# A change to a kernel

A Trainium2 kernel in raw Bass for eight cores. Each change is traced through the code before it is run; then its result is given, and at the end why.

## The inputs

From the reference program:

~~~python
kernel_name = 'mk_seq_preln_d1_jaxref_1024_0b9fb0'
def setup_inputs(seed: int = 0):
    np.random.seed(seed)
    _w = jnp.asarray
    def _L0_attn_setup():
        import jax, jax.numpy as jnp
        import numpy as np
        D_MODEL = 1024
        NUM_HEADS = 16
        HEAD_DIM = D_MODEL // NUM_HEADS
        BATCH = 4
        SEQ = 2048
        def circulant(x, c, b):
            d = c.shape[0]
            y = jnp.fft.irfft(jnp.fft.rfft(x, axis=-1) * jnp.fft.rfft(c), n=d, axis=-1)
            return y + b
        key = jax.random.key(seed)
        ks = jax.random.split(key, 9)
        scale = 1.0 / np.sqrt(D_MODEL)
        inp = {'x': jax.random.normal(ks[0], (BATCH, SEQ, D_MODEL), dtype=jnp.float32), 'wq_c': jax.random.normal(ks[1], (D_MODEL,), dtype=jnp.float32) * scale, 'wq_b': jnp.zeros((D_MODEL,), dtype=jnp.float32), 'wk_c': jax.random.normal(ks[2], (D_MODEL,), dtype=jnp.float32) * scale, 'wk_b': jnp.zeros((D_MODEL,), dtype=jnp.float32), 'wv_c': jax.random.normal(ks[3], (D_MODEL,), dtype=jnp.float32) * scale, 'wv_b': jnp.zeros((D_MODEL,), dtype=jnp.float32), 'wo_c': jax.random.normal(ks[4], (D_MODEL,), dtype=jnp.float32) * scale, 'wo_b': jnp.zeros((D_MODEL,), dtype=jnp.float32)}
        return inp
    _L0_attn_in = _L0_attn_setup()
    def _L0_ffn_setup():
        import jax, jax.numpy as jnp
        import numpy as np
        B, S, D = (1, 2048, 1024)
        E, K, F = (8, 2, 1408)
        NS = 2
        SCALE = 2.5
        def _swiglu_mlp(x, wg, wu, wd):
            return jax.nn.silu(x @ wg) * (x @ wu) @ wd
        key = jax.random.key(seed)
        ks = jax.random.split(key, 8)
        s = 0.02
        return {'hidden_states': jax.random.normal(ks[0], (B, S, D), jnp.float32), 'gate_w': jax.random.normal(ks[1], (E, D), jnp.float32) * s, 'w_gate': jax.random.normal(ks[2], (E, D, F), jnp.float32) * s, 'w_up': jax.random.normal(ks[3], (E, D, F), jnp.float32) * s, 'w_down': jax.random.normal(ks[4], (E, F, D), jnp.float32) * s, 'sw_gate': jax.random.normal(ks[5], (D, F * NS), jnp.float32) * s, 'sw_up': jax.random.normal(ks[6], (D, F * NS), jnp.float32) * s, 'sw_down': jax.random.normal(ks[7], (F * NS, D), jnp.float32) * s}
    _L0_ffn_in = _L0_ffn_setup()
    _d = {
        "L0_attn_x": _L0_attn_in["x"],
        "L0_attn_wq_c": _L0_attn_in["wq_c"],
        "L0_attn_wq_b": _L0_attn_in["wq_b"],
        "L0_attn_wk_c": _L0_attn_in["wk_c"],
        "L0_attn_wk_b": _L0_attn_in["wk_b"],
        "L0_attn_wv_c": _L0_attn_in["wv_c"],
        "L0_attn_wv_b": _L0_attn_in["wv_b"],
        "L0_attn_wo_c": _L0_attn_in["wo_c"],
        "L0_attn_wo_b": _L0_attn_in["wo_b"],
        "L0_ffn_gate_w": _L0_ffn_in["gate_w"],
        "L0_ffn_w_gate": _L0_ffn_in["w_gate"],
        "L0_ffn_w_up": _L0_ffn_in["w_up"],
        "L0_ffn_w_down": _L0_ffn_in["w_down"],
        "L0_ffn_sw_gate": _L0_ffn_in["sw_gate"],
        "L0_ffn_sw_up": _L0_ffn_in["sw_up"],
        "L0_ffn_sw_down": _L0_ffn_in["sw_down"],
    }
    _x0 = _d["L0_attn_x"]
    _d["L0_attn_x"] = jax.random.normal(jax.random.fold_in(jax.random.key(seed), 1), (4, 4096, 1024), dtype=_x0.dtype)
    del _x0
    return _d
~~~

## The kernel

This version passes the check below. Parts that the changes do not touch are left out, as marked.

~~~python
import numpy as np
import ml_dtypes
from contextlib import ExitStack
import concourse.bass as bass
import concourse.mybir as mybir
from concourse.bass_utils import run_bass_kernel_spmd
F32 = mybir.dt.float32
BF16 = mybir.dt.bfloat16
U32 = mybir.dt.uint32
I32 = mybir.dt.int32
AF = mybir.ActivationFunctionType
ALU = mybir.AluOpType
AX = mybir.AxisListType
SEQ, OWN, D = 4096, 2048, 1024
NDT = 8
NH, HD, NPAIR = 16, 64, 8
NTF, NTO = 32, 16
NCH = 4
# ... lines 19 to 25 stand in the diff
NT = (2 * OWN + E * (TS - 1)) // TS
TPE = OWN // TS
TILE = [i // 2 + (i % 2) * ((NT + 1) // 2) for i in range(NT)]
GU_CUT = [(0, 4), (4, 4), (8, 3)]
# ... lines 30 to 48 stand in the diff
            yield "out", tt, half, 8, 4
# ... lines 50 to 68 left out
FILL = list(fill_jobs())
# ... lines 70 to 72 left out
def fill_value(cc, kind, a=0, b=0):
    return NFILL * cc + FILL_NO[kind, a, b] + 1
def slot_value(cc, kind, a=0, b=0):
    return NPJ + fill_value(cc, kind, a, b)
def paced(costs, units, first, last):
    upto, m, spent, total = [], 0, 0, sum(costs)
    for u in range(units):
        while m < len(costs) and spent < total * (u + 1 - first) / (last - first):
            spent += costs[m]
# ... lines 82 to 90 stand in the diff
    for i, (_, _, _, n, _) in enumerate(FILL):
        steps += [(i, k) for k in range(n) if lo <= at + k < hi]
        at += n
# ... lines 94 to 97 left out
FILL_ENDS = [[FILL[i] for i in ends] for _, ends in FILL_AT]
# ... lines 99 to 117 stand in the diff
    gwT = nc.dram_tensor("gwT", [D, E], F32, kind="ExternalInput").ap()
    wgu = [nc.dram_tensor(f"wgu{k}", [E * 128, 2 * NDT * n * 128], F32, kind="ExternalInput").ap()
           for k, (f0, n) in enumerate(GU_CUT)]
    wdn = [nc.dram_tensor(f"wdn{k}", [E * 128, n * D], F32, kind="ExternalInput").ap()
           for k, (f0, n) in enumerate(DN_CUT)]
    swgu_f = nc.dram_tensor("swgu", [NFS, 128, 2 * NDT * 128], F32, kind="ExternalInput").ap()
    swdn_f = nc.dram_tensor("swdn", [4, 128, NFS * 256], F32, kind="ExternalInput").ap()
    swgu = nc.dram_tensor("swgub", [NFS, 128, 2 * NDT * 128], BF16, kind="Internal").ap()
    swdn = nc.dram_tensor("swdnb", [4, 128, NFS * 256], BF16, kind="Internal").ap()
    kd = nc.dram_tensor("kd", [NPAIR, 128, SEQ], BF16, kind="Internal").ap()
    vd = nc.dram_tensor("vd", [NPAIR, 128, 32 * 130], BF16, kind="Internal").ap()
    qd = nc.dram_tensor("qd", [NPAIR, 128, OWN], BF16, kind="Internal").ap()
    out = nc.dram_tensor("out", [OWN, D], F32, kind="ExternalOutput").ap()
    xs = nc.dram_tensor("xs", [E * OWN, DW], BF16, kind="Internal").ap()
    xr = xf.rearrange("(t p) d -> t p d", p=128)
    outr = out.rearrange("(t p) d -> t p d", p=128)
    with ExitStack() as ctx:
        En = ctx.enter_context
        def sem(name):
            return En(nc.semaphore(name))
        consts = En(nc.sbuf_tensor("consts", [128, 8], F32))
        C_EPS = consts[:, 0:1]
        C_NHALF = consts[:, 1:2]
# ... lines 141 to 146 stand in the diff
        gw_sb = En(nc.sbuf_tensor("gw_sb", [128, NDT, E], BF16))
        mv1 = En(nc.sbuf_tensor("mv1", [128, NTF, 2], F32))
# ... lines 149 to 171 left out
        mask = En(nc.sbuf_tensor("mask", [128, NTO, E], BF16))
        cum = En(nc.sbuf_tensor("cum", [128, NTO + 1, E], BF16))
# ... lines 174 to 182 left out
        st6 = En(nc.sbuf_tensor("st6", [128, 4, 12], F32))
# ... lines 184 to 187 left out
        spot = (nc.sbuf_base + 63) // 64 * 64
        def place(name, shape, dt):
            nonlocal spot
            t = nc.alloc_sbuf_tensor_at(name, shape, dt, offset=spot)
            size = 4 if dt == F32 else 2
            for n in shape[1:]:
                size *= n
# ... lines 195 to 205 stand in the diff
        xnT = place("xnT", [128, NDT, SEQ], BF16)
        cqp = [place(f"cqp{i}", [128, NDT, 128], BF16) for i in range(2)]
        ckp = [place(f"ckp{i}", [128, NDT, 128], BF16) for i in range(2)]
# ... lines 209 to 218 stand in the diff
        xn2r = place("xn2r", [128, 4, DW], BF16)
        xn2T = place("xn2T", [128, NDT, 512], BF16)
# ... lines 221 to 225 left out
        sst_at = spot
        sst = [place(f"sst{i}", [128, 2, 256], F32) for i in range(4)]
# ... lines 228 to 233 stand in the diff
        for k, (f0, n) in enumerate(GU_CUT):
            egu[0].append(place(f"egu0{k}", [128, 2, NDT, n * 128], BF16))
# ... lines 236 to 238 left out
        spot = core_end
# ... lines 240 to 251 left out
        psS = [En(nc.psum_tensor(f"psS{i}", [128, 1024], F32)) for i in range(2)]
        psO = En(nc.psum_tensor("psO", [128, 1024], F32))
        psP = [En(nc.psum_tensor(f"psP{i}", [128, 512], F32)) for i in range(2)]
# ... lines 255 to 261 stand in the diff
        bias_in, gw_in = sem("bias_in"), sem("gw_in")
        xa_in = [sem(f"xa_in{i}") for i in range(3)]
# ... lines 264 to 279 stand in the diff
        logit_ok, exp_ok, mask_ok = sem("logit_ok"), sem("exp_ok"), sem("mask_ok")
        pos_ok, w_ok, sc_st, xs_zero = sem("pos_ok"), sem("w_ok"), sem("sc_st"), sem("xs_zero")
        swg_in = [sem(f"swg_in{i}") for i in range(NSWG)]
        swd_in = [sem(f"swd_in{i}") for i in range(2)]
        th_ok = sem("th_ok")
        acc_st = sem("acc_st")
        sst_st = [sem(f"sst_st{i}") for i in range(4)]
        tab_ok, row_ok = sem("tab_ok"), sem("row_ok")
        egu_in = [[sem(f"egu_in{b}{k}") for k in range(len(GU_CUT))] for b in range(2)]
        edn_in = [[sem(f"edn_in{b}{k}") for k in range(len(DN_CUT))] for b in range(2)]
        xg_in = [sem(f"xg_in{s}") for s in range(NXG)]
        xtr, xe_ev = sem("xtr"), sem("xe_ev")
        g_mm, u_mm, g_silu, prod_ev = sem("g_mm"), sem("u_mm"), sem("g_silu"), sem("prod_ev")
        down, y_ev = sem("down"), sem("y_ev")
        y_st = [sem(f"y_st{i}") for i in range(NY)]
        NZERO = E * OWN // 1024
# ... lines 296 to 298 left out
        def _(e):
            e.memset(consts[:, 0:1], EPS)
# ... lines 301 to 317 stand in the diff
            e.wait_ge(set_up, 2)
            e.affine_select(out=identB[:], in_=identB[:], compare_op=ALU.not_equal, fill=1.0,
# ... lines 320 to 328 stand in the diff
            for i in range(E):
# ... lines 330 to 336 left out
            for T in range(NTO):
                e.memset(tokf[:, T:T + 1], float(128 * T))
# ... lines 339 to 351 stand in the diff
                e.wait_ge(x_in, 16 * (cc + 1))
                for tt in range(4):
                    e.tensor_tensor(x1c[:, tt, :], x1c[:, tt, :], bo_sb[:], ALU.add).then_inc(bo_add, 1)
            def scatter(cc):
                e.wait_ge(pos_ok, cc + 1)
                e.wait_ge(w_ok, 2 * cc + 2)
                if cc == 0:
                    e.wait_ge(xs_zero, 16 * NZERO)
                for tt in range(4):
                    for k in range(2):
# ... lines 362 to 367 stand in the diff
                scatter(cc)
                add_bo(cc + 1)
                for q in range(4):
                    for pr in range(2):
                        k = 2 * q + pr
                        e.wait_ge(slot_ev, slot_value(cc, "down", q, pr))
                        if k == 0:
                            e.wait_ge(acc_st, 16 * (cc + 1))
                        e.dma_start(out=outr[4 * cc + 2 * pr:4 * cc + 2 * pr + 2, :, 256 * q:256 * q + 256].rearrange("t p d -> p t d"),
                                    in_=sst[k % 4][:], accum_op=ALU.add).then_inc(sst_st[k % 4], 16)
# ... lines 378 to 453 left out
            for i in range(NY):
# ... lines 455 to 480 stand in the diff
                            ).then_inc(kv_in[b], 16)
            def load_x(cc):
# ... lines 483 to 502 stand in the diff
                    e.dma_start(out=outr[4 * cc:4 * cc + 4].rearrange("t p d -> p t d"), in_=x1c[:]).then_inc(acc_st, 16)
                if kind == "wts" and cc < LAST:
                    e.wait_ge(norm2, 4 * (cc + 1))
                    e.wait_ge(acc_st, 16 * (cc + 1))
# ... lines 507 to 527 stand in the diff
            for kind, a, b, _, _ in FILL:
                after_job(LAST, kind, a, b)
            e.wait_ge(slot_ev, slot_value(LAST, "down", 3, 1))
            e.dma_start(out=outr[4 * LAST:4 * LAST + 4].rearrange("t p d -> p t d"), in_=x1c[:]).then_inc(acc_st, 16)
            e.wait_ge(acc_st, 16 * NCH)
        @blk.tensor
        def _(e):
            free_at = [None, None]
            begun = 0
            def take_bank():
# ... lines 538 to 540 left out
                    e.wait_ge(*free_at[b])
# ... lines 542 to 591 stand in the diff
            project_group(NG - 1)
            def values(u):
                n, kt = u // 32, u % 32
# ... lines 595 to 597 left out
                for h in range(2):
# ... lines 599 to 605 stand in the diff
                b = begun % 2
                e.wait_ge(o_rows, n + 1)
                e.wait_ge(*free_at[b])
                for qb in range(4):
                    ins = e.transpose(psPb[b][:, 128 * qb:128 * qb + 128], orow[:, n % 2, qb, :], identB[:])
                ins.then_inc(turned, 1)
                free_at[b] = (turn_ev, n + 1)
            def fill_step(cc, i, k):
                nonlocal bank
                kind, a, b, steps, _ = FILL[i]
                if kind not in BANKED:
                    return
                if k == 0:
                    if kind == "out" and a == 0 and b == 0:
                        if cc == 0:
                            e.wait_ge(co_in, 16)
                        e.wait_ge(turn_ev, NPAIR * (cc + 1))
                    if kind == "turn":
                        e.wait_ge(norm2, 4 * cc + a + 1)
                    if kind == "logit" or (kind == "gate" and a == 0):
                        e.wait_ge(slot_ev, slot_value(cc, "turn", 3, 0))
                        if cc == 0:
# ... lines 628 to 634 stand in the diff
                    if kind == "down":
# ... lines 636 to 639 left out
                if kind == "out":
                    q0 = a * 128
                    ins = e.matmul(ps[:], outT[cc % 2][:, k, q0:q0 + 128], co_sb[:, k, b * 512:(b + 1) * 512],
# ... lines 643 to 659 left out
                elif kind in ("gate", "up"):
                    ins = e.matmul(ps[:], swg[(NFS * cc + a) % NSWG][:, 1 if kind == "up" else 0, k, :], xn2T[:, k, :],
                                   start=(k == 0), stop=(k == 7))
                else:
                    tt, f = k // NFS, k % NFS
                    if a == 0 and b == 0 and tt == 0:
                        e.wait_ge(slot_ev, slot_value(cc, "up", f))
                    q0 = (2 * b + tt) * 128
                    ins = e.matmul(ps[:, tt * 256:tt * 256 + 256], sprod[:, f, q0:q0 + 128],
                                   swd[(4 * cc + a) % 2][:, f, :], start=(f == 0), stop=(f == NFS - 1))
                if k == steps - 1:
# ... lines 671 to 683 stand in the diff
                        e.wait_ge(ex, u - 1)
                    for h in range(2):
                        rows = slice(64 * h, 64 * (h + 1))
                        ins = e.matmul(psS[u % 2][:, 512 * h:512 * h + 512],
                                       KTp[b][rows, kt * 128:(kt + 1) * 128], QTp[b][rows, qsl],
                                       start=True, stop=True, tile_position=(64 * h, 0))
# ... lines 690 to 698 stand in the diff
                            fill_step(c - 1, i, k)
                    if kt == TURN_AT and n >= 1:
# ... lines 701 to 721 left out
            for i in range(NT):
# ... lines 723 to 748 left out
                for s in range(NSUB):
                    for half in range(2):
# ... lines 751 to 753 left out
                        for f in range(NFT):
                            k = 0 if f < DN_CUT[1][0] else 1
                            ins = e.matmul(psD[n % 2], eprod[b][:, f, s * 128:(s + 1) * 128],
                                           edn[b][k][:, f - DN_CUT[k][0], half * 512:(half + 1) * 512],
                                           start=(f == 0), stop=(f == NFT - 1))
                        ins.then_inc(down, 1)
        @blk.scalar
        def _(e):
# ... lines 762 to 768 stand in the diff
                e.wait_ge(var1, 4 * (g + 1))
# ... lines 770 to 822 left out
        def _(e):
            nstep = 0
            def step(ins):
                nonlocal nstep
                nstep += 1
                ins.then_inc(vstep, 1)
                e.wait_ge(vstep, nstep)
# ... lines 830 to 866 stand in the diff
                for t in range(4 * g, 4 * g + 4):
                    for half in range(2):
                        ins = e.bn_stats(st6[:, t % 4, 6 * half:6 * half + 6],
# ... lines 870 to 886 stand in the diff
                e.wait_ge(o_inv, n + 1)
# ... lines 888 to 891 left out
                e.tensor_tensor(orow[:, n % 2].rearrange("p q (h d) -> p h q d", d=64), o, r,
                                ALU.mult).then_inc(o_rows, 1)
# ... lines 894 to 1066 left out
            def after_job(cc, kind, a, b):
# ... lines 1068 to 1121 left out
                elif kind == "down":
                    k = 2 * a + b
                    if cc == LAST:
                        x1 = x1c[:, 2 * b:2 * b + 2, 256 * a:256 * a + 256]
                        e.tensor_tensor(x1, x1, ps[:].rearrange("p (t d) -> p t d", d=256), ALU.add).then_inc(slot_ev, 1)
                    else:
                        if cc or k >= 4:
                            e.wait_ge(sst_st[k % 4], 16 * (2 * cc + k // 4))
                        e.tensor_copy(sst[k % 4][:], ps[:].rearrange("p (t d) -> p t d", d=256)).then_inc(slot_ev, 1)
                if kind in ("gate", "up"):
# ... lines 1132 to 1144 stand in the diff
                            after_job(c - 1, kind, a, b)
                    if kt == TURN_AT and n >= 1:
# ... lines 1147 to 1170 left out
            for i in range(NT):
# ... lines 1172 to 1182 left out
                for s in range(NSUB):
# ... lines 1184 to 1186 left out
                    elif r == 4:
                        e.wait_ge(acc_st, 16 * NCH)
                    for half in range(2):
                        n = 2 * r + half
                        e.wait_ge(down, n + 1)
                        e.tensor_scalar(yst[r % NY][:, half * 512:(half + 1) * 512], psD[n % 2],
                                        wrow[:, r % NXG:r % NXG + 1], None, ALU.mult).then_inc(y_ev, 1)
    return nc
def _circulant(c):
# ... lines 1196 to 1203 stand in the diff
    both = both.reshape(both.shape[:-2] + (NDT, 128, n * 128))
    both = np.moveaxis(both, -2, -4)
    return np.ascontiguousarray(both.reshape(both.shape[:-4] + (128, 2 * NDT * n * 128)))
def make_inputs(inputs):
    x = np.ascontiguousarray(np.asarray(inputs["L0_attn_x"], np.float32))
# ... lines 1209 to 1218 stand in the diff
            axis=1)),
        "bo": np.ascontiguousarray(np.broadcast_to(np.asarray(inputs["L0_attn_wo_b"], np.float32), (128, D))),
# ... lines 1221 to 1250 left out
~~~

## The check

Each version is built for the chip and then run in the instruction-level simulator with its race detector on. The run must end, and the outputs must be finite and agree with the reference within bounds. A version can fail by a data race, a semaphore race, a deadlock, NaN or inf, wrong values, a read of memory that it has not written, or a refusal by the build. The simulator fills memory that was never written with NaN and refuses most reads of bytes that still belong to an earlier tile. The race detector takes semaphore waits and drains, with what follows from them, as order. Queue order serves between TensorE's matmuls and transposes, except in the row-tile case below; on another engine it does not order a compute instruction's write after an earlier compute instruction's read, whatever the distance. It also counts as data races, when nothing orders them, two engines on one PSUM bank and 32-partition quadrant, reads included; two matmuls from different row tiles of one tiling mode into one bank and quadrant; and two Pool instructions in which different Q7 cores both read or both write the same 16 partitions, the cores being counted from each operand's start partition. A wait on an engine's compute instruction covers its earlier compute instructions. Most reads of SBUF or PSUM bytes last written under another tensor's name are refused, padding included.

## Change 1, to the kernel above

~~~diff
--- before.py
+++ after.py
@@ -19,7 +19,8 @@
 E, F, FS = 8, 1408, 2816
 NFT, NFS = 11, 22
 EPS = 1e-5
-PJOBS = 44
+NCP = NPAIR // 2
+PJOBS = 40
 NG = 8
 TS = 256
 NSUB = TS // 128
@@ -30,19 +31,22 @@
 DN_CUT = [(0, 6), (6, 5)]
 NSTEP = NPAIR * NCH
 NUNIT = 32 * NSTEP
-NPJ = PJOBS * NPAIR
+NPJ = PJOBS * NCP
 TURN_AT = 6
 NY = 6
+NCAST = 14
 NXG = 8
 DW = D + 32
 NSWG = 5
 def proj_order():
     for g in range(NG):
         if g < NCH:
-            yield g
-        yield 4 + g
-        yield from range(12 + 4 * g, 16 + 4 * g)
+            yield from (2 * g, 2 * g + 1)
+        yield from (8 + 2 * g, 9 + 2 * g)
+        yield from (24 + 2 * g, 25 + 2 * g)
 PROJ = list(proj_order())
+PROJ_AT = [(i, k) for i, j in enumerate(PROJ) for k in range(8 if j < 24 else 16)]
+PROJ_ENDS = [at for at, (i, k) in enumerate(PROJ_AT) if at + 1 == len(PROJ_AT) or PROJ_AT[at + 1][0] != i]
 def fill_jobs():
     for tt in range(4):
         for half in range(2):
@@ -82,9 +86,11 @@
             m += 1
         upto.append(m)
     return upto
-PROJ_UPTO = paced([4 if j < 12 else 1 for j in PROJ for _ in range(8)], 32, 0, 32)
+PROJ_UPTO = paced([2 if PROJ[i] < 24 else 1 for i, _ in PROJ_AT], 64, 0, 64)
+PROJ_BEGUN = [PROJ_AT[m - 1][0] + 1 for m in PROJ_UPTO]
+PROJ_ENDED = [sum(at < m for at in PROJ_ENDS) for m in PROJ_UPTO]
 FILL_UPTO = paced([c for _, _, _, n, c in FILL for _ in range(n)], 256, TURN_AT + 2, 250)
-assert PROJ_UPTO[-1] == 8 * PJOBS and FILL_UPTO[-1] == sum(j[3] for j in FILL)
+assert PROJ_UPTO[-1] == len(PROJ_AT) and FILL_UPTO[-1] == sum(j[3] for j in FILL)
 def fill_at(u):
     lo, hi = FILL_UPTO[u - 1] if u else 0, FILL_UPTO[u]
     steps, ends, at = [], [], 0
@@ -99,19 +105,19 @@
 def banks_begun(n, kt):
     c, p = n // NPAIR, n % NPAIR
     if c == 0:
-        return min(NPJ, PJOBS * (p + 1) + -(-PROJ_UPTO[kt] // 8))
+        return min(NPJ, PJOBS * (p // 2 + 1) + PROJ_BEGUN[32 * (p % 2) + kt])
     at, begun = 0, 0
     for kind, _, _, k, _ in FILL:
         if kind in BANKED and at < FILL_UPTO[32 * p + kt]:
             begun += 1
         at += k
     return NPJ + NFILL * (c - 1) + begun
+def kv_set(n):
+    return n % 4 if n < NPAIR else n % 2
 def build_program():
     nc = bass.Bass("TRN2", target_bir_lowering=False)
     xf = nc.dram_tensor("xf", [SEQ, D], F32, kind="ExternalInput").ap()
-    cq = nc.dram_tensor("cq", [D, D], F32, kind="ExternalInput").ap()
-    ck = nc.dram_tensor("ck", [D, D], F32, kind="ExternalInput").ap()
-    cv = nc.dram_tensor("cv", [D, D], F32, kind="ExternalInput").ap()
+    cw = nc.dram_tensor("cw", [NCP, 3, 128, 1024], F32, kind="ExternalInput").ap()
     co = nc.dram_tensor("co", [D, D], F32, kind="ExternalInput").ap()
     bT = nc.dram_tensor("bT", [128, 4 * NDT], F32, kind="ExternalInput").ap()
     bo = nc.dram_tensor("bo", [128, D], F32, kind="ExternalInput").ap()
@@ -141,6 +147,8 @@
         C_EIGHTH = consts[:, 3:4]
         C_M12 = consts[:, 4:5]
         identB = En(nc.sbuf_tensor("identB", [128, 128], BF16))
+        halves = En(nc.sbuf_tensor("halves", [128, 2, 256], BF16))
+        diff = En(nc.sbuf_tensor("diff", [128, 256], F32))
         before = En(nc.sbuf_tensor("before", [128, 128], BF16))
         onesB = En(nc.sbuf_tensor("onesB", [128, 128], BF16))
         biasT = En(nc.sbuf_tensor("biasT", [128, 4 * NDT], F32))
@@ -195,11 +203,20 @@
             spot += size
             return t
         core_at = spot
-        QTp = [place(f"QTp{i}", [128, OWN], BF16) for i in range(2)]
-        KTp = [place(f"KTp{i}", [128, SEQ], BF16) for i in range(2)]
-        Vp = [place(f"Vp{i}", [128, 32, 130], BF16) for i in range(2)]
+        QTp, KTp, Vp = [], [], []
+        def place_pair(i):
+            QTp.append(place(f"QTp{i}", [128, OWN], BF16))
+            KTp.append(place(f"KTp{i}", [128, SEQ], BF16))
+            Vp.append(place(f"Vp{i}", [128, 32, 130], BF16))
+        for i in range(2):
+            place_pair(i)
+        xnst = nc.alloc_sbuf_tensor_at("xnst", [128, 4, D], BF16, offset=spot)
         PT = place("PT", [128, 4, 1024], BF16)
         outT = [place(f"outT{i}", [128, NPAIR, 512], BF16) for i in range(2)]
+        after_core = spot
+        spot -= NPAIR * 512 * 2
+        cst = [place(f"cst{i}", [128, 2, 4, 128], F32) for i in range(2)]
+        assert spot == after_core
         orow = place("orow", [128, 2, 4, 128], BF16)
         rinv = place("rinv", [128, 2, 2, 4], F32)
         core_end = spot
@@ -209,10 +226,10 @@
         cvp = [place(f"cvp{i}", [128, NDT, 128], BF16) for i in range(2)]
         xst_at = spot
         xst = place("xst", [128, 12, D], F32)
-        xnst = place("xnst", [128, 4, D], BF16)
         assert spot <= 229344, spot
         spot = xst_at
-        zero = place("zero", [128, 8 * DW], BF16)
+        for i in range(2, 4):
+            place_pair(i)
         spot = core_end
         co_sb = place("co_sb", [128, NDT, D], BF16)
         bo_sb = place("bo_sb", [128, D], F32)
@@ -228,6 +245,8 @@
         x1c_at = spot
         x1c = place("x1c", [128, 4, D], F32)
         shared_end = spot
+        assert spot <= 229344, spot
+        zero = place("zero", [128, DW], BF16)
         assert spot <= 229344, spot
         egu, edn = [[], []], [[], []]
         spot = core_at
@@ -255,7 +274,6 @@
         psPb = [psP[i][:].bitcast(BF16) for i in range(2)]
         psOv = psO[:].rearrange("p (h x) -> p h x", x=512)[:, :, 0:260].rearrange(
             "p h (q e) -> p h q e", e=65)
-        psT = [psS[i // 2][:, 512 * (i % 2):512 * (i % 2) + 512].bitcast(BF16) for i in range(4)]
         psGU = [psS[i // 2][:, 512 * (i % 2):512 * (i % 2) + 512] for i in range(4)]
         psD = [psO[:, 512 * i:512 * i + 512] for i in range(2)]
         set_up = sem("set_up")
@@ -264,16 +282,15 @@
         var1, rs1_ok, nm1_ok, norm1, tr1 = sem("var1"), sem("rs1_ok"), sem("nm1_ok"), sem("norm1"), sem("tr1")
         xnt_v, xnt_s = sem("xnt_v"), sem("xnt_s")
         v_ones, zero_ok = sem("v_ones"), sem("zero_ok")
-        wq_in = [sem(f"wq_in{i}") for i in range(2)]
-        wk_in = [sem(f"wk_in{i}") for i in range(2)]
-        wv_in = [sem(f"wv_in{i}") for i in range(2)]
+        cst_in = [sem(f"cst_in{i}") for i in range(2)]
+        w_sum = sem("w_sum")
         proj, fill, slot_ev = sem("proj"), sem("fill"), sem("slot_ev")
         turned, turn_ev = sem("turned"), sem("turn_ev")
         qk, ex, pv = sem("qk"), sem("ex"), sem("pv")
         o_inv, o_rows = sem("o_inv"), sem("o_rows")
-        kv_st = [sem(f"kv_st{i}") for i in range(2)]
+        kv_st = [sem(f"kv_st{i}") for i in range(4)]
         kv_in = [sem(f"kv_in{i}") for i in range(2)]
-        sh_cast = sem("sh_cast")
+        sh_cast = [sem(f"sh_cast{i}") for i in range(2)]
         co_in, bo_in, x_in, bo_add = sem("co_in"), sem("bo_in"), sem("x_in"), sem("bo_add")
         vstep = sem("vstep")
         var_ok, rs_ok, norm2 = sem("var_ok"), sem("rs_ok"), sem("norm2")
@@ -301,17 +318,16 @@
             e.memset(consts[:, 1:2], -0.5)
             e.memset(consts[:, 3:4], 0.125)
             e.memset(consts[:, 4:5], -12.0)
-            def load_pair(p):
-                cols = slice(128 * p, 128 * (p + 1))
-                if p >= 2:
-                    e.wait_ge(proj, PJOBS * (p - 1))
-                e.dma_start(out=cqp[p % 2][:], in_=cq.rearrange("(t p) n -> p t n", p=128)[:, :, cols]
-                            ).then_inc(wq_in[p % 2], 16)
-                e.dma_start(out=ckp[p % 2][:], in_=ck.rearrange("(t p) n -> p t n", p=128)[:, :, cols]
-                            ).then_inc(wk_in[p % 2], 16)
-                e.dma_start(out=cvp[p % 2][:], in_=cv.rearrange("(t p) n -> p t n", p=128)[:, :, cols]
-                            ).then_inc(wv_in[p % 2], 16)
-            load_pair(0)
+            def sum_weights(j):
+                if j >= 2:
+                    e.wait_ge(proj, PJOBS * (j - 1))
+                for k, to in enumerate((cqp, ckp, cvp)):
+                    m = 3 * j + k
+                    e.wait_ge(cst_in[m % 2], 16 * (m // 2 + 1))
+                    to_v = to[j % 2][:].rearrange("p (t s) n -> p t s n", s=2)
+                    e.tensor_tensor(to_v[:, :, 0, :], cst[m % 2][:, 0], cst[m % 2][:, 1], ALU.add).then_inc(w_sum, 1)
+                    e.tensor_tensor(to_v[:, :, 1, :], cst[m % 2][:, 0], cst[m % 2][:, 1],
+                                    ALU.subtract).then_inc(w_sum, 1)
             e.dma_start(out=biasT[:], in_=bT).then_inc(bias_in, 16)
             e.memset(identB[:], 0.0).then_inc(set_up, 1)
             e.memset(before[:], 1.0).then_inc(set_up, 1)
@@ -320,9 +336,14 @@
                             base=0, pattern=[[-1, 128]], channel_multiplier=1).then_inc(set_up, 1)
             e.affine_select(out=before[:], in_=before[:], compare_op=ALU.is_ge, fill=0.0,
                             base=-1, pattern=[[1, 128]], channel_multiplier=-1).then_inc(set_up, 1)
+            e.wait_ge(set_up, 4)
+            for k in range(4):
+                e.tensor_scalar(halves[:, k // 2, 128 * (k % 2):128 * (k % 2) + 128], identB[:],
+                                -0.5 if k == 3 else 0.5, None, ALU.mult).then_inc(set_up, 1)
+            sum_weights(0)
             for i in range(2):
                 e.memset(Vp[i][:], 1.0).then_inc(v_ones, 1)
-            load_pair(1)
+            sum_weights(1)
             e.memset(onesB[:], 1.0)
             e.memset(ones8[:], 1.0)
             e.memset(cum[:, 0, :], 0.0)
@@ -339,13 +360,20 @@
             e.iota(pint[:], pattern=[[0, 1]], base=0, channel_multiplier=1).then_inc(set_up, 1)
             e.dma_start(out=gw_sb[:], in_=gwT.rearrange("(t p) e -> p t e", p=128)).then_inc(gw_in, 16)
             e.wait_ge(norm1, NTF)
+            e.wait_ge(tr1, NTF)
             e.memset(zero[:], 0.0).then_inc(zero_ok, 1)
-            for p in range(2, NPAIR):
-                load_pair(p)
-                for k in range(4 * (p - 2), min(NFS, 4 * (p - 1))):
-                    e.dma_start(out=swgu[k], in_=swgu_f[k], max_dma_last_dim=4096).then_inc(sh_cast, 16)
-                if p >= 4:
-                    e.dma_start(out=swdn[p - 4], in_=swdn_f[p - 4], max_dma_last_dim=4096).then_inc(sh_cast, 16)
+            for i in range(2, 4):
+                e.memset(Vp[i][:], 1.0).then_inc(v_ones, 1)
+            def cast_gu(k, sm):
+                e.dma_start(out=swgu[k], in_=swgu_f[k], max_dma_last_dim=4096).then_inc(sh_cast[sm], 16)
+            sum_weights(2)
+            for p in range(NPAIR):
+                if p:
+                    e.wait_ge(pv, 32 * p)
+                if p == 2:
+                    sum_weights(3)
+                for k in range(2 * p, min(NCAST, 2 * p + 2)):
+                    cast_gu(k, 0)
             e.wait_ge(proj, NPJ)
             e.dma_start(out=co_sb[:], in_=co.rearrange("(t p) n -> p t n", p=128)).then_inc(co_in, 16)
             def add_bo(cc):
@@ -362,6 +390,11 @@
                         e.indirect_dma_start(
                             out=xs, out_offset=bass.IndirectOffsetOnAxis(ap=pos_i[:, 4 * cc + tt, k:k + 1], axis=0),
                             in_=xn2r[:, tt, :], in_offset=None).then_inc(sc_st, 16)
+            for k in range(NCAST, NFS):
+                e.wait_ge(pv, 32 * NPAIR + 6 * (k - NCAST))
+                cast_gu(k, 1)
+            for k in range(4):
+                e.dma_start(out=swdn[k], in_=swdn_f[k], max_dma_last_dim=4096).then_inc(sh_cast[1], 16)
             e.wait_ge(bo_in, 16)
             add_bo(0)
             for cc in range(LAST):
@@ -455,26 +488,47 @@
                 e.wait_ge(y_st[i], 16 * ((NT * NSUB + NY - 1 - i) // NY))
         @blk.sync
         def _(e):
-            for g in range(NG):
+            def load_weights(m):
+                if m >= 2:
+                    e.wait_ge(w_sum, 2 * (m - 1))
+                e.dma_start(out=cst[m % 2][:].rearrange("p a t n -> p (a t n)"), in_=cw[m // 3, m % 3]
+                            ).then_inc(cst_in[m % 2], 16)
+            def load_rows(g):
                 if g >= 3:
                     e.wait_ge(norm1, 4 * (g - 2))
                 e.dma_start(out=xst[:, (4 * g) % 12:(4 * g) % 12 + 4, :],
                             in_=xr[4 * g:4 * g + 4].rearrange("t p d -> p t d")).then_inc(xa_in[g % 3], 16)
-            for p in range(NPAIR):
-                e.wait_ge(slot_ev, PJOBS * (p + 1))
-                e.dma_start(out=kd[p], in_=KTp[p % 2][:]).then_inc(kv_st[p % 2], 16)
-                e.dma_start(out=vd[p], in_=Vp[p % 2][:].rearrange("p a b -> p (a b)")).then_inc(kv_st[p % 2], 16)
-                e.dma_start(out=qd[p], in_=QTp[p % 2][:]).then_inc(kv_st[p % 2], 16)
-                if p == 0:
+            load_rows(0)
+            for m in range(2):
+                load_weights(m)
+            for g in range(1, 3):
+                load_rows(g)
+            for m in range(2, 6):
+                load_weights(m)
+            for g in range(3, NG):
+                load_rows(g)
+            def zeros(k):
+                rows = xs[1024 * k:1024 * (k + 1)].rearrange("(p r) d -> p r d", p=128)
+                e.dma_start(out=rows, in_=bass.broadcast_tensor_aps(rows, zero[:].rearrange("p (o x) -> p o x", o=1))[1]
+                            ).then_inc(xs_zero, 16)
+            for j in range(NCP):
+                e.wait_ge(slot_ev, PJOBS * (j + 1))
+                if j + 2 < NCP:
+                    for m in range(3 * (j + 2), 3 * (j + 3)):
+                        load_weights(m)
+                for p in range(2 * j, 2 * j + 2):
+                    e.dma_start(out=kd[p], in_=KTp[p % 4][:]).then_inc(kv_st[p % 4], 16)
+                    e.dma_start(out=vd[p], in_=Vp[p % 4][:].rearrange("p a b -> p (a b)")).then_inc(kv_st[p % 4], 16)
+                    e.dma_start(out=qd[p], in_=QTp[p % 4][:]).then_inc(kv_st[p % 4], 16)
+                if j == 0:
                     e.wait_ge(zero_ok, 1)
-                for k in range(2 * p, 2 * p + 2):
-                    e.dma_start(out=xs[1024 * k:1024 * (k + 1)].rearrange("(p r) d -> p (r d)", p=128),
-                                in_=zero[:]).then_inc(xs_zero, 16)
+                for k in range(2 * j, 2 * j + 2):
+                    zeros(k)
             def load_kv(n):
                 c, p, b = n // NPAIR, n % NPAIR, n % 2
                 if c == 1:
-                    e.wait_ge(kv_st[b], 48 * 4)
-                e.wait_ge(pv, 32 * (n - 1))
+                    e.wait_ge(kv_st[p % 4], 48 * 2)
+                e.wait_ge(pv, 32 * (n - 3 if n < NPAIR + 2 else n - 1))
                 e.dma_start(out=KTp[b][:], in_=kd[p]).then_inc(kv_in[b], 16)
                 e.dma_start(out=Vp[b][:].rearrange("p a b -> p (a b)"), in_=vd[p]).then_inc(kv_in[b], 16)
                 e.dma_start(out=QTp[b][:, 512 * c:512 * c + 512], in_=qd[p][:, 512 * c:512 * c + 512]
@@ -483,20 +537,25 @@
                 e.dma_start(out=x1c[:], in_=xr[4 * cc:4 * cc + 4].rearrange("t p d -> p t d")).then_inc(x_in, 16)
             def load_swg(cc, f):
                 k = NFS * cc + f
+                if k == NCAST:
+                    e.wait_ge(sh_cast[1], 16 * (NFS - NCAST + 4))
                 if k >= NSWG:
                     e.wait_ge(fill, fill_value((k - NSWG) // NFS, "up", (k - NSWG) % NFS))
                 e.dma_start(out=swg[k % NSWG][:].rearrange("p a t f -> p (a t f)"), in_=swgu[f]
                             ).then_inc(swg_in[k % NSWG], 16)
             def load_swd(cc, q):
                 k = 4 * cc + q
+                if k == 0:
+                    e.wait_ge(sh_cast[1], 16 * (NFS - NCAST + 4))
                 if k >= 2:
                     e.wait_ge(fill, fill_value((k - 2) // 4, "down", (k - 2) % 4, 1))
                 e.dma_start(out=swd[k % 2][:].rearrange("p f d -> p (f d)"), in_=swdn[q]).then_inc(swd_in[k % 2], 16)
             def first_loads(cc):
                 for f in range(NSWG):
                     load_swg(cc, f)
-                for q in range(2):
-                    load_swd(cc, q)
+                if cc:
+                    for q in range(2):
+                        load_swd(cc, q)
             def after_job(cc, kind, a, b):
                 if kind == "rows" and cc < LAST:
                     e.wait_ge(slot_ev, slot_value(cc, "out", 3, 1))
@@ -507,21 +566,29 @@
                     load_x(cc + 1)
                 if kind == "up" and a + NSWG < NFS:
                     load_swg(cc, a + NSWG)
+                if kind == "up" and a == 10 and cc == 0:
+                    for q in range(2):
+                        load_swd(cc, q)
                 if kind == "down" and b == 1 and a < 2:
                     load_swd(cc, a + 2)
             e.wait_ge(proj, NPJ)
             e.dma_start(out=bo_sb[:], in_=bo).then_inc(bo_in, 16)
+            for n in range(NPAIR, NPAIR + 2):
+                load_kv(n)
+            for i in range(2, 4):
+                e.wait_ge(kv_st[i], 48 * 2)
+            e.wait_ge(pv, 32 * NPAIR)
             load_x(0)
-            load_kv(NPAIR)
-            e.wait_ge(sh_cast, 16 * (NFS + 4))
-            e.wait_ge(xs_zero, 16 * NZERO)
+            e.wait_ge(sh_cast[0], 16 * NCAST)
             for n in range(NPAIR, NSTEP):
                 cc = n // NPAIR - 1
                 if n % NPAIR == 0:
                     first_loads(cc)
                 for kt in range(32):
-                    if kt == 3 and n + 1 < NSTEP:
+                    if kt == 3 and NPAIR + 1 < n + 1 < NSTEP:
                         load_kv(n + 1)
+                    if n < NPAIR + 2 and kt % 8 == 4:
+                        zeros(8 + 4 * (n - NPAIR) + kt // 8)
                     for kind, a, b, _, _ in FILL_ENDS[32 * (n % NPAIR) + kt]:
                         after_job(cc, kind, a, b)
             first_loads(LAST)
@@ -542,50 +609,52 @@
                 begun += 1
                 free_at[b] = (slot_ev, begun)
                 return b
-            e.wait_ge(set_up, 4)
+            e.wait_ge(set_up, 8)
             bank = 0
-            def project(p, m):
+            def project(c, m):
                 nonlocal bank
-                b = p % 2
-                j, dt = PROJ[m // 8], m % 8
+                b = c % 2
+                i, k = PROJ_AT[m]
+                j = PROJ[i]
                 if m == 0:
-                    lvl = 16 * (p // 2 + 1)
-                    e.wait_ge(wq_in[b], lvl)
-                    e.wait_ge(wk_in[b], lvl)
-                    e.wait_ge(wv_in[b], lvl)
-                if dt == 0:
+                    e.wait_ge(w_sum, 6 * (c + 1))
+                if k == 0:
                     bank = take_bank()
                 pj = psP[bank]
-                if j < 4:
-                    ins = e.matmul(pj[:], cqp[b][:, dt, :], xnT[:, dt, j * 512:(j + 1) * 512],
-                                   start=(dt == 0), stop=(dt == NDT - 1))
-                elif j < 12:
-                    kc = j - 4
-                    ins = e.matmul(pj[:], ckp[b][:, dt, :], xnT[:, dt, kc * 512:(kc + 1) * 512],
-                                   start=(dt == 0), stop=(dt == NDT - 1))
+                sd, dt = k // 4 % 2, k % 4
+                at = 2 * dt + sd
+                if j < 24:
+                    w, i = (cqp, j) if j < 8 else (ckp, j - 8)
+                    ins = e.matmul(pj[:, 256 * sd:256 * sd + 256], w[b][:, at, :], xnT[:, at, 256 * i:256 * i + 256],
+                                   start=(dt == 0), stop=(dt == 3))
+                    last = k == 7
                 else:
-                    kt = j - 12
-                    ins = e.matmul(pj[:, 0:128], xnT[:, dt, kt * 128:(kt + 1) * 128], cvp[b][:, dt, :],
-                                   start=(dt == 0), stop=(dt == NDT - 1))
-                if dt == NDT - 1:
+                    t = 2 * (j - 24) + k // 8
+                    x0 = 256 * (k // 8) + 128 * sd
+                    ins = e.matmul(pj[:, x0:x0 + 128], xnT[:, at, t * 128:(t + 1) * 128], cvp[b][:, at, :],
+                                   start=(dt == 0), stop=(dt == 3))
+                    last = k == 15
+                if last:
                     ins.then_inc(proj, 1)
             first = 0
             def project_group(g):
                 nonlocal first
                 e.wait_ge(xnt_v, 2 * (g + 1))
                 e.wait_ge(xnt_s, 2 * (g + 1))
-                while first < 8 * PJOBS and PROJ[first // 8] in ((g,) if g < NCH else ()) + (4 + g,) + tuple(
-                        range(12 + 4 * g, 16 + 4 * g)):
+                jobs = ((2 * g, 2 * g + 1) if g < NCH else ()) + (8 + 2 * g, 9 + 2 * g, 24 + 2 * g, 25 + 2 * g)
+                while first < len(PROJ_AT) and PROJ[PROJ_AT[first][0]] in jobs:
                     project(0, first)
                     first += 1
             for g in range(NG):
                 for t in range(4 * g, 4 * g + 4):
                     e.wait_ge(norm1, t + 1)
-                    if t >= 4:
-                        e.wait_ge(xnt_s if t % 2 else xnt_v, (t - 4) // 2 + 1)
-                    for dt in range(NDT):
-                        ins = e.transpose(psT[t % 4][:, dt * 128:(dt + 1) * 128],
-                                          xnst[:, t % 4, dt * 128:(dt + 1) * 128], identB[:])
+                    if t >= 2:
+                        e.wait_ge(xnt_s if t % 2 else xnt_v, (t - 2) // 2 + 1)
+                    for dt in range(4):
+                        for half in range(2):
+                            ins = e.matmul(psS[t % 2][:, 256 * dt:256 * dt + 256],
+                                           xnst[:, t % 4, 512 * half + 128 * dt:512 * half + 128 * dt + 128],
+                                           halves[:, half, :], start=(half == 0), stop=(half == 1))
                     ins.then_inc(tr1, 1)
                 if g >= 1:
                     project_group(g - 1)
@@ -599,7 +668,7 @@
                     for qb in range(4):
                         ins = e.matmul(psO[:, 512 * h + 65 * qb:512 * h + 65 * qb + 65],
                                        PT[:, u % 4, 512 * h + 128 * qb:512 * h + 128 * qb + 128],
-                                       Vp[n % 2][:, kt, 65 * h:65 * h + 65],
+                                       Vp[kv_set(n)][:, kt, 65 * h:65 * h + 65],
                                        start=(kt == 0 and qb == 0), stop=(kt == 31), skip_group_check=True)
                 ins.then_inc(pv, 1)
             def turn_rows(n):
@@ -628,7 +697,7 @@
                             e.wait_ge(gw_in, 16)
                     if kind == "rank":
                         e.wait_ge(mask_ok, cc + 1)
-                        e.wait_ge(set_up, 5)
+                        e.wait_ge(set_up, 9)
                     if kind == "gate":
                         q = NFS * cc + a
                         e.wait_ge(swg_in[q % NSWG], 16 * (q // NSWG + 1))
@@ -671,13 +740,14 @@
                     ins.then_inc(fill, 1)
             for n in range(NSTEP):
                 c, p = n // NPAIR, n % NPAIR
-                b = n % 2
+                b = kv_set(n)
                 qsl = slice(c * 512, (c + 1) * 512)
                 if c == 0:
-                    e.wait_ge(slot_ev, PJOBS * (p + 1))
+                    e.wait_ge(slot_ev, PJOBS * (p // 2 + 1))
                 else:
                     e.wait_ge(kv_in[b], 48 * ((n - NPAIR) // 2 + 1))
-                m = 0
+                if c == 0 and p % 2 == 0:
+                    m = 0
                 for kt in range(32):
                     u = n * 32 + kt
                     if u >= 2:
@@ -690,9 +760,9 @@
                     ins.then_inc(qk, 1)
                     if u >= 2:
                         values(u - 2)
-                    if c == 0 and p + 1 < NPAIR:
-                        while m < PROJ_UPTO[kt]:
-                            project(p + 1, m)
+                    if c == 0 and p // 2 + 1 < NCP:
+                        while m < PROJ_UPTO[32 * (p % 2) + kt]:
+                            project(p // 2 + 1, m)
                             m += 1
                     if c >= 1:
                         for i, k in FILL_AT[32 * p + kt][0]:
@@ -762,7 +832,7 @@
             def columns_out(t):
                 e.wait_ge(tr1, t + 1)
                 e.activation(xnT[:, :, t * 128:(t + 1) * 128],
-                             psT[t % 4].rearrange("p (dt c) -> p dt c", c=128), AF.Copy).then_inc(xnt_s, 1)
+                             psS[t % 2][:].rearrange("p (dt c) -> p dt c", c=128), AF.Copy).then_inc(xnt_s, 1)
             e.wait_ge(set_up, 2)
             for g in range(NG):
                 Ts = slice(4 * g, 4 * g + 4)
@@ -830,37 +900,46 @@
             def wide(ap, like):
                 return bass.broadcast_tensor_aps(like, ap)[1]
             taken = 0
-            def project_out(p, i):
+            def project_out(c, i):
                 nonlocal taken
-                b = p % 2
                 j = PROJ[i]
                 pj = psP[taken % 2]
-                e.wait_ge(proj, PJOBS * p + i + 1)
+                lo, hi = 2 * c, 2 * c + 1
+                e.wait_ge(proj, PJOBS * c + i + 1)
                 if i == 0:
-                    if p == 0:
+                    if c == 0:
                         e.wait_ge(bias_in, 16)
-                        e.wait_ge(v_ones, 2)
-                    if p >= 2:
-                        e.wait_ge(pv, (p - 1) * 32)
-                        e.wait_ge(kv_st[b], 48 * (p // 2))
-                if j < 4:
-                    e.tensor_scalar(QTp[b][:, j * 512:(j + 1) * 512], pj[:], biasT[:, p:p + 1],
-                                    None, ALU.add).then_inc(slot_ev, 1)
-                elif j < 12:
-                    kc = j - 4
-                    e.tensor_scalar(KTp[b][:, kc * 512:(kc + 1) * 512], pj[:],
-                                    biasT[:, NDT + p:NDT + p + 1], None, ALU.add).then_inc(slot_ev, 1)
+                    if c < 2:
+                        e.wait_ge(v_ones, 2 * (c + 1))
+                    else:
+                        e.wait_ge(pv, 32 * (hi - 3))
+                        for p in (lo, hi):
+                            e.wait_ge(kv_st[p % 4], 48)
+                e.wait_ge(slot_ev, taken)
+                if j < 24:
+                    to, at, k = (QTp, 0, j) if j < 8 else (KTp, NDT, j - 8)
+                    cols = slice(256 * k, 256 * k + 256)
+                    step(e.tensor_copy(diff[:], pj[:, 256:512]))
+                    e.scalar_tensor_tensor(to[lo % 4][:, cols], pj[:, 0:256], biasT[:, at + lo:at + lo + 1],
+                                           diff[:], ALU.add, ALU.add)
+                    e.scalar_tensor_tensor(to[hi % 4][:, cols], pj[:, 0:256], biasT[:, at + hi:at + hi + 1],
+                                           diff[:], ALU.add, ALU.subtract).then_inc(slot_ev, 1)
                 else:
-                    e.tensor_copy(Vp[b][:, j - 12, :].rearrange("p (a b) -> p a b", b=65)[:, :, 0:64],
-                                  pj[:, 0:128].rearrange("p (a b) -> p a b", b=64)).then_inc(slot_ev, 1)
+                    t = 2 * (j - 24)
+                    ab = pj[:].rearrange("p (t s h d) -> p t s h d", t=2, s=2, d=64)
+                    df = diff[:].rearrange("p (t h d) -> p t h d", t=2, d=64)
+                    step(e.tensor_copy(df, ab[:, :, 1]))
+                    for p, op in ((lo, ALU.add), (hi, ALU.subtract)):
+                        v = Vp[p % 4][:, t:t + 2, :].rearrange("p t (h e) -> p t h e", e=65)[:, :, :, 0:64]
+                        ins = e.tensor_tensor(v, ab[:, :, 0], df, op)
+                    ins.then_inc(slot_ev, 1)
                 taken += 1
-            def group_out(g):
-                for t in (4 * g, 4 * g + 2):
-                    e.wait_ge(tr1, t + 1)
-                    e.tensor_copy(xnT[:, :, t * 128:(t + 1) * 128],
-                                  psT[t % 4].rearrange("p (dt c) -> p dt c", c=128)).then_inc(xnt_v, 1)
-            def first_pair_out(g):
-                for _ in range(6 if g < NCH else 5):
+            def tile_out(t):
+                e.wait_ge(tr1, t + 1)
+                e.tensor_copy(xnT[:, :, t * 128:(t + 1) * 128],
+                              psS[t % 2][:].rearrange("p (dt c) -> p dt c", c=128)).then_inc(xnt_v, 1)
+            def first_couple_out(g):
+                for _ in range(6 if g < NCH else 4):
                     project_out(0, taken)
             for g in range(NG):
                 e.wait_ge(xa_in[g % 3], 16 * (g // 3 + 1))
@@ -870,17 +949,18 @@
                                          xst[:, t % 12, half * 512:(half + 1) * 512])
                     step(ins)
                     e.bn_aggr(mv1[:, t, :], st6[:, t % 4, :]).then_inc(var1, 1)
+                    if g >= 1 and t % 2:
+                        tile_out(t - 5)
                 Ts = slice(4 * g, 4 * g + 4)
                 e.wait_ge(rs1_ok, 2 * g + 2)
                 e.scalar_tensor_tensor(nm1[:, Ts], mv1[:, Ts, 0], -1.0, rs1[:, Ts], ALU.mult,
                                        ALU.mult).then_inc(nm1_ok, 1)
-                if g >= 1:
-                    group_out(g - 1)
                 if g >= 2:
-                    first_pair_out(g - 2)
-            group_out(NG - 1)
-            first_pair_out(NG - 2)
-            first_pair_out(NG - 1)
+                    first_couple_out(g - 2)
+            for t in (NTF - 4, NTF - 2):
+                tile_out(t)
+            for g in (NG - 2, NG - 1):
+                first_couple_out(g)
             def normalise(n):
                 e.wait_ge(pv, (n + 1) * 32)
                 e.reciprocal(rinv[:, n % 2], psOv[:, :, :, 64]).then_inc(o_inv, 1)
@@ -1132,13 +1212,14 @@
                     small_steps(3)
             for n in range(NSTEP):
                 c, p = n // NPAIR, n % NPAIR
-                i = 0
+                if p % 2 == 0:
+                    i = 0
                 for kt in range(32):
                     if kt == 1 and n >= 1:
                         normalise(n - 1)
-                    if c == 0 and p + 1 < NPAIR:
-                        while i < PROJ_UPTO[kt] // 8:
-                            project_out(p + 1, i)
+                    if c == 0 and p // 2 + 1 < NCP:
+                        while i < PROJ_ENDED[32 * (p % 2) + kt]:
+                            project_out(p // 2 + 1, i)
                             i += 1
                     if c >= 1:
                         for kind, a, b, _, _ in FILL_ENDS[32 * p + kt]:
@@ -1196,8 +1277,12 @@
     c = np.asarray(c, np.float32)
     idx = (np.arange(D)[None, :] - np.arange(D)[:, None]) % D
     return np.ascontiguousarray(c[idx])
+ORDER = [p // 2 + NCP * (p % 2) for p in range(NPAIR)]
+def _blocks(c):
+    m = _circulant(c)[:D // 2].reshape(4, 128, 2, NCP, 128)
+    return np.ascontiguousarray(m.transpose(3, 1, 2, 0, 4)).reshape(NCP, 128, 1024)
 def _biasT(b):
-    return np.ascontiguousarray(np.asarray(b, np.float32).reshape(NDT, 128).T)
+    return np.ascontiguousarray(np.asarray(b, np.float32).reshape(NDT, 128)[ORDER].T)
 def _gate_up(g, u, f0, n):
     fs = slice(f0 * 128, (f0 + n) * 128)
     both = np.stack([g[..., fs], u[..., fs]], axis=-3)
@@ -1209,10 +1294,8 @@
     wg, wu, wd, sg, su, sd = (np.asarray(inputs["L0_ffn_" + n], np.float32) for n in (
         "w_gate", "w_up", "w_down", "sw_gate", "sw_up", "sw_down"))
     base = {
-        "cq": _circulant(inputs["L0_attn_wq_c"]),
-        "ck": _circulant(inputs["L0_attn_wk_c"]),
-        "cv": _circulant(inputs["L0_attn_wv_c"]),
-        "co": _circulant(inputs["L0_attn_wo_c"]),
+        "cw": np.stack([_blocks(inputs[f"L0_attn_w{k}_c"]) for k in "qkv"], axis=1),
+        "co": np.ascontiguousarray(_circulant(inputs["L0_attn_wo_c"]).reshape(NPAIR, 128, D)[ORDER].reshape(D, D)),
         "bT": np.ascontiguousarray(np.concatenate(
             [_biasT(inputs["L0_attn_wq_b"]), _biasT(inputs["L0_attn_wk_b"]),
              _biasT(inputs["L0_attn_wv_b"]), _biasT(inputs["L0_attn_wo_b"])],
~~~

### Trace

1. The diff in order:
- `PJOBS` 44 to 40, `NCP` = 4, `NPJ` = 160, `NCAST` = 14. `proj_order` is rebuilt; `PROJ_AT` and `PROJ_ENDS` are new.
- `PROJ_UPTO` now covers 64 units; `PROJ_BEGUN`, `PROJ_ENDED`, `banks_begun` and `kv_set` follow.
- `cw` replaces `cq`, `ck`, `cv`. New tiles are `halves`, `diff`, `cst`, `QTp/KTp/Vp[2..3]`, with `xnst` over `PT` and a small `zero`.
- `psT` goes. `cst_in`, `w_sum`, four `kv_st` and two `sh_cast` appear.
- gpsimd: `sum_weights`, `halves`, casts paced by `pv`, eight late casts before `add_bo(0)`.
- sync: weight loads, stores per couple, `zeros`, new `load_kv` waits, late `load_swd`.
- tensor: transposes through `halves`, half-size projections. vector: `project_out` with `diff`, `tile_out`.
- host: `_blocks`, `ORDER`.

2. Algebra. With M[i,j] = c[(j-i)%D], M is [[A,B],[B,A]]. `halves` is [0.5I, 0.5I] and [0.5I, -0.5I], so `psS` gets (a+b)/2 and (a-b)/2 at `xnT` index 2dt and 2dt+1. `cst[:,0] ± cst[:,1]` gives A+B and A-B at the same indices, `at = 2 * dt + sd`. Then s+d is the low block and s-d the high one. `ORDER` sends pair 2c to block c and 2c+1 to block c+4, for biases and rows of `co` alike. The values agree.

3. Does a `start` wipe an open group? In `project`, for the jobs with `j < 24`, `sd = k // 4 % 2` runs four matmuls into columns 0..255, then four into 256..511; the other jobs run four such groups, each into 128 columns of its own. The Trainium skill's page on PSUM says `first_mm` clears the bits of the whole bank but not the data; each group is finished when the next starts, so nothing is lost. The `halves` matmuls finish each 256-column slice before the next too.

4. `diff` is rewritten for each job. `e.wait_ge(slot_ev, taken)` waits for the previous job's last reader, and `step` orders the copy before its readers. Each vector instruction has one PSUM input, with `diff` in SBUF, which the PSUM page allows.

5. `cst`: two tiles of 4096 bytes exactly cover `outT[1]`. Load m waits `w_sum` 2(m-1), both sums of m-2: m=2 waits 2, m=8 waits 14. m=8 needs `sum_weights(2)`, which needs `proj` 40, already met once `slot_ev` is 40. m=11 waits 20, met by couple 3's first sums after `pv` 64. `outT[1]` is first needed in chunk 1, after `project` waited `w_sum` 24.

6. Sets 2 and 3 take 2 x 20608 = 41216 bytes over `xst` (49152). Their first writes follow `norm1` NTF in gpsimd, and vector waits `v_ones` 4 for c=1. For c=2, `pv` 32*(5-3)=64 covers pairs 0 and 1, and `kv_st` 48 their stores. c=3 waits 128.

7. Does PE meet a cycle on the couple c=2? Total cost is 384+256=640, so 10 per unit: five steps at unit 0, ten at unit 1. The first ended job reaches vector at kt=1, after PE's `values(u - 2)` has brought `pv` to 64. No cycle there. PE at n=2 waits `slot_ev` 80, and `PROJ_ENDED[63]` is 40, so vector gets there.

8. `load_kv(8)` waits `kv_st[0]` 96 and `pv` 160, which ends n=4, the last user of set 0; n=9 waits 192 for n=5; n=10 waits 288 for n=8. `load_x(0)` waits `kv_st[2..3]` 96 and `pv` 256. `zeros` makes 8 + 8 = 16 = `NZERO`. `sh_cast[0]` gets 14 increments of 16, `sh_cast[1]` 8+4=12; both waits match. `set_up` now reaches 8 with `halves` and 9 with `pint`, and the waits were moved.

9. The late casts on gpsimd deserve a question: what sits behind them? The order is
`e.wait_ge(pv, 32 * NPAIR + 6 * (k - NCAST))` for k=14..21, that is `pv` 256, 262, 268, 274, ..., 298, then `e.wait_ge(bo_in, 16)` and `add_bo(0)`. So `bo_add` stays 0 until `pv` is 298. `pv` 298 needs `values(297)`, which PE issues at u=299, unit 43 of chunk 1 (n=9, kt=11).

10. Who needs `add_bo(0)` before that? Chunk 0's fill starts in n=8: `FILL_UPTO` is paced from unit `TURN_AT + 2` = 8, and `fill_jobs` yields the eight "out" jobs first, each 8 steps of cost 4. Vector's handling of "out" is in left-out lines. The printed lines still constrain it: sync stores `x1c` to `out` after waiting only `slot_value(cc, "out", 3, 1)`, so the out jobs put their sums into `x1c`. `add_bo` reads and writes the same `x1c[:, tt, :]` after waiting only for `x_in` (and `bo_in`), so in the passing version something must order the two updates, most likely a vector wait on `bo_add`, raised once per tt.

11. With that wait, run it. The costs of out are 8 x 32 = 256. Gate and up are 44 jobs of 8 steps, down 8 jobs of 44 steps; even at cost 1 they add 704, so the total is at least 960. Job 2 begins when 64 is spent: at the latest 64*242/960 = 16 units after unit 8, unit 24; with cost 4 and 2 for the 512- and 256-column steps it is near unit 14. Job 2 needs the bank of out(0,0), and `take_bank` waits `free_at`, a `slot_ev` that vector gives only after evicting out(0,0). Vector stands at `bo_add`.

12. PE therefore stops before unit 25, so `pv` stays below 256+24 = 280. Gpsimd needs 298 before `add_bo(0)`. Earlier the gpsimd stream ran `add_bo(0)` with no `pv` wait ahead of it, so the cycle is new. Can another increment help? `pv` is raised only in `values`, on PE, behind the stalled instruction. ACT and sync do not raise it. Pacing is fixed in Python, so every schedule meets it.

13. Other places: `zero` lies past `shared_end`; the listed shared tiles alone sum to about 127232 bytes past `core_end`, beyond `xst`'s end at 126976, so it does not meet sets 2 and 3. The total cannot be formed with the left-out lines.

14. Weighing: the couple projections, the new sets and the sums close. What remains is the ring gpsimd (`pv` 298) to PE (`slot_ev` of an out job) to vector (`bo_add`) to gpsimd. It rests on an inferred wait in unprinted lines, but the ordering of `x1c` makes it likely. The forecast is a hang early in chunk 1, in n=8.

Verdict before the run: it deadlocks (chance of passing: 10 in 100).

### Result

The version deadlocked.

~~~text
DeadlockException: Deadlock detected!
simulate(): machine quiescent with 5 timeline(s) still parked — deadlock:
  Core 0: PE waits for DVE, DVE waits for PL, PL waits for PE.
  Core 0: PE is stuck at I-7022 (EventSemaphore, just before kernel.py:711): slot_ev (Sem120) is 160 and must be >= 161. DVE I-31857 (TensorTensor, kernel.py:1159) would add 1, but comes 1 instruction after I-31856, where DVE is stuck; 263 more instructions would add to it.
  Core 0: DVE is stuck at I-31856 (EventSemaphore, just before kernel.py:1159): bo_add (Sem139) is 0 and must be >= 1. PL I-306 (TensorTensor, kernel.py:382) would add 1, but comes 16 instructions after I-290, where PL is stuck; 15 more instructions would add to it.
  Core 0: PL is stuck at I-290 (EventSemaphore, just before kernel.py:368): pv (Sem125) is 269 and must be >= 274. PE I-7037 (Matmult, kernel.py:669) would add 1, but comes 15 instructions after I-7022, where PE is stuck; 754 more instructions would add to it.
  Core 0: SP is stuck at I-1101 (EventSemaphore, just before kernel.py:532): pv (Sem125) is 269 and must be >= 288. PE I-7037 (Matmult, kernel.py:669) would add 1, but comes 15 instructions after I-7022, where PE is stuck; 754 more instructions would add to it.
  Core 0: ACT is stuck at I-27340 (EventSemaphore, just before kernel.py:877): qk (Sem123) is 271 and must be >= 272. PE I-7028 (Matmult, kernel.py:757) would add 1, but comes 6 instructions after I-7022, where PE is stuck; 752 more instructions would add to it.
~~~

## Trying a fix

Steps 9 to 12 found it: PE lacks `slot_ev` 161 (NPJ 160 plus one), DVE lacks `bo_add` 1, and PL, ahead of `add_bo(0)`, lacks `pv` 274, the fourth late cast's 256+18, at 269. The bias add must precede the paced casts.

~~~diff
--- before.py
+++ after.py
@@ -391,4 +391,6 @@
                             out=xs, out_offset=bass.IndirectOffsetOnAxis(ap=pos_i[:, 4 * cc + tt, k:k + 1], axis=0),
                             in_=xn2r[:, tt, :], in_offset=None).then_inc(sc_st, 16)
+            e.wait_ge(bo_in, 16)
+            add_bo(0)
             for k in range(NCAST, NFS):
                 e.wait_ge(pv, 32 * NPAIR + 6 * (k - NCAST))
@@ -396,6 +398,4 @@
             for k in range(4):
                 e.dma_start(out=swdn[k], in_=swdn_f[k], max_dma_last_dim=4096).then_inc(sh_cast[1], 16)
-            e.wait_ge(bo_in, 16)
-            add_bo(0)
             for cc in range(LAST):
                 scatter(cc)
~~~

`add_bo(0)` now needs only `bo_in` and `x_in`, which sync supplies once `pv` is 256. DVE can then release the banks and `pv` can pass 298. The first need for `sh_cast[1]` is `load_swg` of f=14, after the job up 9, likely far past unit 43, and PE can advance meanwhile. Counts and space are unchanged. A race or wrong value later in the run may have been hidden, especially in left-out lines. Chance of passing: 77 in 100.

The patched version passed the check.

The run confirms that with `add_bo(0)` first, the program ends with correct outputs and no race reported; it was not run on a chip. The patch cures the fault and keeps every late cast, though the first now also comes behind the four adds. The sentence "The bias add must precede the paced casts" is too strict: the first three casts wait for `pv` 256, 262 and 268, which PE reached, so the add had only to come before the wait of the fourth. The forecast's "likely far past unit 43" guesses at left-out costs.

## Why change 1 failed

A wait holds every later instruction of its engine, so `add_bo(0)` inherited the `pv` waits of the late casts although it reads nothing that they write. The rule comes from the code and the message. Before the change no `pv` wait stood ahead of `add_bo(0)`. A chip would hang too, since the semaphore waits form the cycle; the Trainium skill's page on hangs lists unsatisfiable waits as a cause.

The trace in hindsight. The verdict before the first run was right. Steps 9 to 12 decided it. DVE's wait on `bo_add` stood in left-out lines and was inferred in step 10; the message confirms it. Step 12's bound of unit 25 holds: `pv` stopped at 269, and `qk` 271 puts PE at unit 14 (u=270), as step 11 estimated.

Step 8 holds: `load_kv(9)` waits 32 * (9 - 3) = 192, which ends n=5, the last earlier user of set 1. Step 13 is wrong to call its tiles "listed": the shared placements printed sum to 61696 bytes, and the rest of its 127232 rests on left-out placements. The patched version keeps those placements and passed.

To carry over. When paced waits on one engine's progress are inserted into another engine's in-order stream, check every later increment in that stream: whether the paced engine, directly or through a third, needs it before it can reach the awaited count.
